# A change to a kernel

A Trainium2 kernel in raw Bass. Each change is traced through the code before it is run; then its result is given, and at the end why.

## The inputs

From the reference program:

~~~python
kernel_name = 'mk_vit_tower_d1_tok_img768_r4_1b4a77'
~~~

The reference program's inputs, by name, type and shape:

~~~text
x: float32 [32, 3, 96, 96]
L0_tok_W_repr: float32 [5, 3]
L0_tok_b_repr: float32 [5]
L0_tok_W_proj: float32 [5, 192, 256]
L0_tok_b_proj: float32 [5, 192]
L0_attn_W_qkv: float32 [2304, 192]
L0_attn_W_out: float32 [192, 768]
L0_ffn_gate_w: float32 [192, 8]
L0_ffn_gate_b: float32 [8]
L0_ffn_w1: float32 [8, 192, 768]
L0_ffn_b1: float32 [8, 768]
L0_ffn_w2: float32 [8, 768, 192]
L0_ffn_b2: float32 [8, 192]
~~~

## The kernel

This version passes the check below. Parts that the changes do not touch are left out, as marked.

~~~python
from contextlib import ExitStack
import numpy as np
import concourse.bass as bass
from concourse import mybir
ALU = mybir.AluOpType
ACT = mybir.ActivationFunctionType
AX = mybir.AxisListType
F32 = mybir.dt.float32
F32R = mybir.dt.float32r
FP16 = mybir.dt.float16
U32 = mybir.dt.uint32
I32 = mybir.dt.int32
IMAGES, CHANNELS, SIDE, PATCH = 32, 3, 96, 16
GRID = SIDE // PATCH
PER_IMAGE = GRID * GRID
TOKENS = IMAGES * PER_IMAGE
REPR, D = 5, 192
HEADS, DH = 12, 64
HD = HEADS * DH
EXPERTS, FF = 8, 768
P = 128
NB = 4
BT = TOKENS // NB
TT = 96
NT = BT // TT
KX = CHANNELS * PATCH * PATCH // P
DA, DB = 128, 64
PAIRS = HEADS // 2
GROUP = 2
GT = GROUP * PER_IMAGE
NU = BT // GT
HALF = 64
# ... lines 33 to 38 left out
SLOT = 128
FFT = (TOKENS + EXPERTS * (SLOT - 1)) // SLOT
MORE = FFT - EXPERTS
FCH = FF // P
UP = FF + FF // 2 + FCH
SPARE_ROW = TOKENS
FULL = TOKENS // SLOT
# ... lines 46 to 52 stand in the diff
OPENING = [("bias",)] + [("tok", t) for t in range(NT)] + [("xt", t) for t in range(NT)] + QK + VALUES
MIDDLE = ([("tok", t) for t in range(NT)] + [("xt", t) for t in range(NT)] + [("o", 0), ("o", 1)]
          + QK[0:2] + [("gt", 0)] + QK[2:3] + [("o", 2)] + QK[3:5] + [("gt", 1)] + QK[5:8] + [("gt", 2)] + QK[8:]
          + VALUES)
FINAL = [("o", 0), ("o", 1), ("gt", 0), ("o", 2), ("gt", 1), ("gt", 2)]
assert len(MIDDLE) % len(ACC) == 0
def product(key, b, opening=False):
    if opening:
        n, blocks = OPENING.index(key), 0
    elif isinstance(b, int) and b == NB - 1:
        n, blocks = len(OPENING) + FINAL.index(key), b
    else:
        n, blocks = len(OPENING) + MIDDLE.index(key), b
    return n % len(ACC), n // len(ACC) + blocks * (len(MIDDLE) // len(ACC))
# ... lines 67 to 76 left out
def build(nc, xT, w_proj, reps, b_proj, w_qkv, w_out, gate_w, gate_b, w1_b1, w2, b2, out):
    table = nc.dram_tensor("token_table", [TOKENS + 1, 2 * D], F32, kind="Internal").ap()
    with ExitStack() as ctx:
        def sb(name, shape, dt=F32):
            return ctx.enter_context(nc.sbuf_tensor(name, shape, dt))
# ... lines 82 to 90 left out
        def sem(name):
            return ctx.enter_context(nc.semaphore(name))
        psum = ctx.enter_context(nc.psum_tensor("psum", [P, 8, 512], F32))
# ... lines 94 to 104 left out
        bias = sb("bias", [TT, D])
        wq_in, wq_parts = sb_shared(("wq_in", [P, 4, 3 * HD], F32), ("wq_parts", [P, 4, 3 * HD], F32R))
        wqA_hi, wqA_lo, wqB = [wq_parts[:, i, :] for i in range(3)]
# ... lines 108 to 114 stand in the diff
        wp_last = w2s[:, :, :, :].rearrange("p e c d -> p (e c d)")[:, 0:2 * REPR * D].rearrange(
            "p (r h e) -> p r h e", r=REPR, h=2)
        ident = sb("ident", [P, P])
        ones = sb("ones", [P, TT])
        before = sb("before", [TT, TT], FP16)
        all1 = sb("all1", [TT, TT], FP16)
        minus_half = sb("minus_half", [TT, 1])
        iota_i = sb("iota_i", [TT, SLOT], I32)
        iota = sb("iota", [TT, SLOT])
        left_i = sb("left_i", [TT, NT], I32)
        left = sb("left", [TT, NT])
# ... lines 126 to 130 left out
        xnB_lo = xnB_lo2[0:DB, :]
        xnA_hi, xnB = xn_hi[:, 0, :], xn_hi[:, 1, :]
        qT = sb("qT", [P, PAIRS, BT])
        kT2 = sb("kT", [P, 2, PAIRS, BT])
# ... lines 135 to 137 left out
        oT = sb("oT", [P, PAIRS, BT])
        top = sb("top", [SPAN, 2, HEADS])
        total = sb("total", [SPAN, 2, HEADS])
# ... lines 141 to 155 stand in the diff
        over = sb("over", [TT, NT, FULL])
        nth = sb("nth", [TT, NB * NT])
        slot_f = sb("slot_f", [TT, NT])
        at_slot = sb("at_slot", [TT, NB * NT, SLOT], FP16)
        at_rank = sb("at_rank", [TT, NT, SLOT], FP16)
        in_first = sb("in_first", [TT, (NB - 1) * NT, EXPERTS], FP16)
        none = sb("none", [TT, NT])
        nth_more = sb("nth_more", [TT, NB * NT])
# ... lines 164 to 170 left out
        in_tile = sb("in_tile", [TT, NB * NT, MORE], FP16)
# ... lines 172 to 174 left out
        ids = sb("ids", [SLOT, FFT], U32)
# ... lines 176 to 195 left out
        wo_here = sem("wo_here")
# ... lines 197 to 200 left out
        free = [sem(f"acc_free{i}") for i in ACC]
# ... lines 202 to 204 left out
        small_full, small_free = sem("small_full"), sem("small_free")
# ... lines 206 to 208 left out
        ln_rstd = sem("ln_rstd")
        xn_ready = sem("xn_ready")
        xn_hi_ready = sem("xn_hi_ready")
        rows_ready = sem("rows_ready")
# ... lines 213 to 218 stand in the diff
        ids_full, ids_ready = sem("ids_full"), sem("ids_ready")
        dve_step = sem("dve_step")
        pool_step = sem("pool_step")
# ... lines 222 to 234 left out
        def acc(bank):
            return psum[:, ACC[bank], :]
        def taken(eng, slot):
            bank, before_it = slot
            eng.wait_ge(free[bank], before_it + 1)
        def all_taken(eng, keys, b, opening=False, following=None):
            last = {}
# ... lines 242 to 246 left out
        def complete(eng, slot):
            bank, before_it = slot
            eng.wait_ge(full[bank], before_it + 1)
# ... lines 250 to 258 left out
        def passed(name, eng):
            eng.sem_inc(waited[name], 1)
        block = ctx.enter_context(nc.Block())
        @block.sync
        def _(sp):
            sp.sem_inc(rows_sent, 16)
            sp.dma_start(wr_br[:, :], reps).then_inc(wp_here, 16)
            sp.dma_start(wp, w_proj).then_inc(wp_here, 16)
            sp.dma_start(xb[:, :, :], xT[0]).then_inc(x_here, 16)
            sp.dma_start(bp[:, :], b_proj).then_inc(br_here, 16)
            for i, cols in enumerate(WQ_PIECES):
                sp.dma_start(wqA_in[:, cols], w_qkv[0:DA, cols]).then_inc(wq_here[i], 16)
                sp.dma_start(wqB_in[0:DB, cols], w_qkv[DA:D, cols]).then_inc(wq_here[i], 16)
# ... lines 272 to 278 stand in the diff
                sp.wait_ge(xn_ready, NT * b)
                sp.dma_start(xb[:, :, :], xT[b]).then_inc(x_here, 16)
            load_x(1)
            sp.dma_start(w1s[:, :, :], w1_b1).then_inc(w1_here, 16)
            sp.dma_start(b2s[:, :, :], b2.partition_broadcast(P)).then_inc(b2_here, 16)
            def send_rows(b):
                sp.wait_ge(rows_ready, NT * b + NT + 1)
                sp.dma_start(table[b * BT:(b + 1) * BT, :].rearrange("(t p) d -> p t d", p=TT),
                             rows[:, :, :]).then_inc(rows_sent, 16)
            for b in range(NB - 1):
                if b + 2 < NB:
                    load_x(b + 2)
                send_rows(b)
                if b == 0:
                    sp.wait_ge(weff_ready[CHANNELS - 1], 1)
                    sp.dma_start(w2s[:, :, :, :], w2).then_inc(w2_here, 16)
        @block.tensor
        def _(pe):
            def into(slot):
                bank, before_it = slot
                pe.wait_ge(free[bank], before_it)
                return acc(bank)
            def tokens(t, slot):
                dst = into(slot)
                for k in range(KX):
                    mm = pe.matmul(dst[0:TT, 0:D], xb[:, k, t * TT:(t + 1) * TT], weff[:, k // 2, k % 2, :],
                                   start=(k == 0), stop=(k == KX - 1))
                mm.then_inc(full[slot[0]], 1)
            def turn_xn(t, slot, ready, src, col):
                dst = into(slot)
                pe.wait_ge(*ready)
                pe.transpose(dst[0:DA, 0:TT], src[:, t, col:col + DA], ident[0:TT, 0:TT])
                pe.transpose(dst[0:DB, TT:2 * TT], src[:, t, col + DA:col + D],
                             ident[0:TT, 0:TT]).then_inc(full[slot[0]], 1)
            def split_product(dst, parts):
                for i, (lhsT, rhs) in enumerate(parts):
                    mm = pe.matmul(dst, lhsT, rhs, start=(i == 0), stop=(i == len(parts) - 1))
                return mm
            def heads(which, c, slot):
                dst = into(slot)
                col = (0 if which == "q" else HD) + c * P
# ... lines 320 to 323 left out
            def values(g, f, slot):
                dst = into(slot)
                col = 2 * HD + f * (HD // 2)
# ... lines 327 to 332 left out
            def scores(g, b):
                pe.wait_ge(sc_free, NU * b + g + 1)
                for c in range(PAIRS):
                    for i in range(GROUP):
                        t0 = g * GT + i * PER_IMAGE
                        for k in range(2):
                            heads_ = slice(DH * k, DH * (k + 1))
                            mm = pe.matmul(psum[HALF * i:HALF * i + PER_IMAGE, SIDE_BANKS[k],
# ... lines 341 to 343 left out
                mm.then_inc(sc_full, 1)
            def turn_probs(g, b):
                pe.wait_ge(probs_ready, NU * b + g + 1)
                pe.wait_ge(tr_free, NU * b + g + 1)
                for j in range(HEADS):
                    for i in range(GROUP):
                        image = slice(HALF * i, HALF * i + PER_IMAGE)
                        cols = slice(j * PER_IMAGE, (j + 1) * PER_IMAGE)
                        mm = pe.matmul(psum[image, TR_BANK, cols], probs[image, g, cols], ident[image, image],
                                       start=True, stop=True)
                mm.then_inc(tr_full, 1)
            def attend(g, b):
                pe.wait_ge(tr_free, NU * b + g + 2)
                pe.wait_ge(av_free, NU * b + g + 1)
                for c in range(PAIRS):
                    for k in range(2):
                        col, j = (2 * c + k) * DH, k * PAIRS + c
                        for i in range(GROUP):
                            image = slice(HALF * i, HALF * i + PER_IMAGE)
                            at = (PAIRS + c) * PER_IMAGE
                            mm = pe.matmul(psum[DH * k:DH * (k + 1), SIDE_BANKS[i], at:at + PER_IMAGE],
                                           v[image, g, col:col + DH],
                                           probsT[image, g % 2, j * PER_IMAGE:(j + 1) * PER_IMAGE],
                                           start=True, stop=True)
                mm.then_inc(av_full, 1)
            def project(t, slot, b):
                dst = into(slot)
                pe.wait_ge(av_free, NU * b + (TT * (t + 1) - 1) // GT + 2)
                for c in range(PAIRS):
# ... lines 373 to 405 stand in the diff
                for i in range(t0, t1):
# ... lines 407 to 413 stand in the diff
            def keep_clock(n, bank):
                for _ in range(n):
                    pe.transpose(psum[:, bank, 0:P], ident[:, :], ident[:, :])
            pe.wait_ge(ident_ready, 1)
            keep_clock(32, SMALL_BANK)
            pe.wait_ge(wp_here, 32)
            slot = product(("bias",), 0, opening=True)
            dst = into(slot)
            for r in range(REPR):
                for i in range(2):
                    pe.matmul(dst[0:TT, 0:D], br[:, r:r + 1].to_broadcast([P, TT]), wp[:, i, r, :],
                              start=(r == 0 and i == 0), stop=False)
            pe.wait_ge(br_here, 16)
            pe.matmul(dst[0:TT, 0:D], ones[0:REPR, :], bp[:, :], start=False, stop=True).then_inc(full[slot[0]], 1)
            pe.wait_ge(x_here, 16)
            order = [0, 2, 1]
            for c in order:
                pe.wait_ge(weff_ready[c], 1)
                for t in range(NT):
                    slot = product(("tok", t), 0, opening=True)
                    dst = into(slot) if c == order[0] else acc(slot[0])
                    for i in range(2):
                        mm = pe.matmul(dst[0:TT, 0:D], xb[:, 2 * c + i, t * TT:(t + 1) * TT], weff[:, c, i, :],
                                       start=(c == order[0] and i == 0), stop=(c == order[-1] and i == 1))
                    if c == order[-1]:
                        mm.then_inc(full[slot[0]], 1)
# ... lines 440 to 444 left out
            for n, key in enumerate(QK):
# ... lines 446 to 448 left out
                heads(*key, product(key, 0, opening=True))
            for n, (_, g, f) in enumerate(VALUES):
                values(g, f, product(("v", g, f), 0, opening=True))
# ... lines 452 to 456 left out
                    turn_probs(0, 0)
                    scores(3, 0)
            def body(b, last):
# ... lines 460 to 466 stand in the diff
                def products(*keys):
                    for key in keys:
                        heads(*key, product(key, b))
# ... lines 470 to 472 left out
                if last:
# ... lines 474 to 478 left out
                    project_to(0)
                    attend(3, b)
                    project_to(1)
# ... lines 482 to 491 stand in the diff
                    turn_xn(t, product(("xt", t), b), (xn_ready, NT * b + NT + t + 1), xn, 0)
                pe.wait_ge(x_here, 16 * b + 32)
                tokens(0, product(("tok", 0), b))
                tokens(1, product(("tok", 1), b))
# ... lines 496 to 498 left out
                tokens(2, product(("tok", 2), b))
# ... lines 500 to 525 left out
                scores(2, b + 1)
                next_values((2, 1), (3, 0))
                turn_probs(0, b + 1)
                ranks(b)
# ... lines 530 to 550 stand in the diff
                pe.wait_ge(fx_ready, j)
                pe.transpose(dst[0:DA, 0:SLOT], xg[j % 4][:, D:D + DA], ident[:, :])
                pe.transpose(dst[0:DB, SLOT:2 * SLOT], xg[j % 4][:, D + DA:2 * D], ident[:, :]).then_inc(fxt_full, 1)
            def up(j, between=None):
                p2, w = j % 2, w1_of(j)
                if j >= EXPERTS:
                    pe.wait_ge(w1_ready, j - EXPERTS + 1)
                pe.wait_ge(fx_ready, j + 2)
                for c in range(FCH):
                    at = c // 2 * P
                    pe.matmul(psum[:, 2 * p2 + c % 2, at:at + SLOT], w[:, c * P:(c + 1) * P], fxA[p2],
                              start=(c < 2), stop=False)
                if between is not None:
                    between()
                for c in range(FCH):
                    at, half = c // 2 * P, slice(DB * (c % 2), DB * (c % 2 + 1))
                    mm = pe.matmul(psum[:, 2 * p2 + c % 2, at:at + SLOT], w[half, FF + at:FF + at + P],
                                   fxB[p2][half, :], start=False, stop=(c >= FCH - 2))
                mm.then_inc(up_full, 1)
            def down(j):
                if j < EXPERTS:
                    w = w2s[:, j:j + 1, :, :]
                else:
                    if j == EXPERTS:
                        pe.wait_ge(tiles_ready, 1)
                    e = pe.value_load(tile_expert[0:1, j - EXPERTS:j - EXPERTS + 1], min_val=0, max_val=EXPERTS - 1)
# ... lines 577 to 582 stand in the diff
                    mm = pe.matmul(psum[:, Y_BANKS[j % 2], 0:D], hidT[j % 2][:, c * P:(c + 1) * P],
# ... lines 584 to 590 stand in the diff
                if j + 2 < FFT:
                    turn_x(j + 2)
                down(j)
        @block.scalar
        def _(act):
            act.sem_inc(tr_free, 1)
            act.sem_inc(av_free, 1)
# ... lines 598 to 602 left out
            for i, cols in enumerate(WQ_PIECES):
                act.wait_ge(wq_here[i], 32)
                act.copy(wqA_hi[:, cols], wqA_in[:, cols]).then_inc(wq_hi_ready, 1)
                act.copy(wqB[0:DB, cols], wqB_in[0:DB, cols]).then_inc(wq_hi_ready, 1)
                if i == 0:
                    slot = product(("bias",), 0, opening=True)
                    complete(act, slot)
                    act.copy(bias[:, :], acc(slot[0])[0:TT, 0:D]).then_inc(free[slot[0]], 1)
# ... lines 611 to 619 left out
            def take_q(c, slot):
                complete(act, slot)
                act.copy(qT[:, c, :], acc(slot[0])[:, 0:BT]).then_inc(free[slot[0]], 1)
            def take_k(c, slot):
                complete(act, slot)
                act.copy(kT[:, c, :], acc(slot[0])[:, 0:BT]).then_inc(free[slot[0]], 1)
# ... lines 626 to 630 left out
            def take_v(g, f, slot):
                complete(act, slot)
                act.copy(v[0:SPAN, g, f * (HD // 2):(f + 1) * (HD // 2)],
                         acc(slot[0])[0:SPAN, 0:HD // 2]).then_inc(free[slot[0]], 1)
            def take_probs(g, b):
                act.wait_ge(tr_full, NU * b + g + 1)
                act.copy(probsT[:, g % 2, :], psum[0:SPAN, TR_BANK, 0:WIDTH]).then_inc(tr_free, 1)
# ... lines 638 to 644 left out
            for key in QK:
                take(*key, product(key, 0, opening=True))
            for n, (_, g, f) in enumerate(VALUES):
                take_v(g, f, product(("v", g, f), 0, opening=True))
# ... lines 649 to 652 left out
            def body(b, last):
                def next_values(*which):
                    for g, f in which:
                        take_v(g, f, product(("v", g, f), b))
# ... lines 657 to 664 stand in the diff
                        take(*key, product(key, b))
                if last:
                    for g in range(2):
                        take_probs(g + 1, b)
                        take_attended(g, b)
                    take_probs(3, b)
                    take_attended(2, b)
# ... lines 672 to 681 stand in the diff
                    take_attended(g, b)
                    take_xn_hi(g, product(("xt", g), b))
                take_attended(3, b)
# ... lines 685 to 706 left out
            def take_w1(j):
# ... lines 708 to 712 left out
                act.copy(w1_of(j), w1s[:, bass.ds(e, 1), :].rearrange("p o f -> p (o f)")).then_inc(w1_ready, 1)
# ... lines 714 to 727 left out
        def _(dve):
            steps = [0]
            def own(ins):
                ins.then_inc(dve_step, 1)
                steps[0] += 1
                dve.wait_ge(dve_step, steps[0])
            def layernorm_stats(src, kind, t):
                own(dve.bn_stats(stats[:, kind, t, :], src))
                passed("dve", dve)
                dve.bn_aggr(mv[:, kind, t, :], stats[:, kind, t, :]).then_inc(ln_stats, 1)
            def layernorm(dst, src, kind, t, n_before):
                dve.wait_ge(ln_rstd, n_before + 1)
                return dve.tensor_scalar(dst, src, mv[:, kind, t, 0:1], rstd[:, kind, t:t + 1],
                                         ALU.subtract, ALU.mult)
            def take_tokens(t, slot):
                complete(dve, slot)
                dve.tensor_tensor(h[:, t, :], acc(slot[0])[0:TT, 0:D], bias[:, :], ALU.add).then_inc(free[slot[0]], 1)
                taken(dve, slot)
                layernorm_stats(h[:, t, :], 0, t)
            def take_xn_lo(t, slot, n_before):
                dve.wait_ge(xn_hi_ready, n_before + 1)
                src = acc(slot[0])
                for col, images, n, at in PIECES[t]:
                    dve.tensor_tensor(in_images(xnA_lo, at, images, n), in_tile_of(src, col, images, n),
                                      in_images(xnA_hi, at, images, n), ALU.subtract)
                    ins = dve.tensor_tensor(in_images(xnB_lo, at, images, n),
                                            in_tile_of(src[0:DB, :], TT + col, images, n),
                                            in_images(xnB[0:DB, :], at, images, n), ALU.subtract)
                ins.then_inc(free[slot[0]], 1)
# ... lines 757 to 767 left out
            def soften(g, b):
                dve.wait_ge(sc_full, NU * b + g + 1)
                sc = psum[0:SPAN, SIDE_BANKS[0]:SIDE_BANKS[1] + 1, 0:WIDTH // 2].rearrange("p k (c n) -> p k c n", c=PAIRS)
                most = over_sides(top[:, g % 2, :])
                own(dve.tensor_reduce(most, sc, AX.X, ALU.max))
                dve.tensor_tensor(probs[:, g, :].rearrange("p (k c n) -> p k c n", k=2, c=PAIRS), sc,
                                  most.unsqueeze(3).to_broadcast([SPAN, 2, PAIRS, PER_IMAGE]),
                                  ALU.subtract).then_inc(sc_free, 1)
            def normalise(g, b):
                dve.wait_ge(exp_ready, NU * b + g + 1)
                ex = probs[:, g, :].rearrange("p (h n) -> p h n", h=HEADS)
                own(dve.tensor_reduce(total[:, g % 2, :], ex, AX.X, ALU.add))
# ... lines 780 to 790 stand in the diff
            dve.memset(xn_hi[:, :, :].bitcast(F32), 0.0)
            dve.memset(psum[:, SIDE_BANKS[0]:TR_BANK + 1, :], 0.0).then_inc(sc_free, 1)
            dve.wait_ge(wp_here, 32)
            for c in range(CHANNELS - 1):
                for r in range(REPR):
                    s = r * CHANNELS + c
                    if r == 0:
                        own(dve.tensor_scalar(weff[:, c, :, :], wp[:, :, r, :], wr[:, s:s + 1], None, ALU.mult))
                    else:
                        ins = dve.scalar_tensor_tensor(weff[:, c, :, :], wp[:, :, r, :], wr[:, s:s + 1],
                                                       weff[:, c, :, :], ALU.mult, ALU.add)
                        if r < REPR - 1:
                            own(ins)
                        else:
                            ins.then_inc(weff_ready[c], 1)
# ... lines 806 to 817 left out
            own(dve.tensor_copy(iota[:, :], iota_i[:, :]))
            dve.tensor_scalar(bounds[:, :], iota[:, 0:FULL + 1], float(SLOT), None, ALU.mult)
            dve.memset(filled[:, :], 0.0)
            own(dve.tensor_copy(left[:, :], left_i[:, :]))
            def soften_all(b):
                soften(0, b)
                soften(1, b)
                normalise(0, b)
                soften(2, b)
                normalise(1, b)
# ... lines 828 to 833 stand in the diff
                def take_o(t):
                    slot = product(("o", t), b)
                    complete(dve, slot)
                    dve.tensor_tensor(rows[:, t, 0:D], acc(slot[0])[0:TT, 0:D], hres[:, t, :],
                                      ALU.add).then_inc(free[slot[0]], 1)
                    taken(dve, slot)
# ... lines 840 to 862 stand in the diff
                    if b < NB - 1:
                        dve.tensor_tensor(filled[:, :], rk[0:TT, NT * EXPERTS:(NT + 1) * EXPERTS], filled[:, :],
                                          ALU.add).then_inc(small_free, 1)
                    own(dve.tensor_tensor(place[:, :, :], place[:, :, :], onehots[:, tiles, :], ALU.mult))
                    own(dve.tensor_reduce(rank[:, :], place[:, :, :], AX.X, ALU.add))
                def slots_at(dst, slots):
                    for t in range(NT):
                        ins = dve.tensor_scalar(dst[:, t, :], iota[:, :], slots[:, t:t + 1], left[:, t:t + 1],
                                                ALU.is_equal, ALU.mult)
                    return ins
                def tiles_of_tokens(b):
                    tiles = slice(b * NT, (b + 1) * NT)
# ... lines 875 to 880 left out
                def place_tokens(b):
                    tiles = slice(b * NT, (b + 1) * NT)
                    rank_tokens(b)
                    tiles_of_tokens(b)
                    dve.scalar_tensor_tensor(in_first[:, tiles, :], nth[:, tiles].unsqueeze(2).to_broadcast([TT, NT, EXPERTS]),
                                             0.0, onehots[:, tiles, :], ALU.is_equal, ALU.mult)
                    own(slots_at(at_slot[:, tiles, :], slot_f))
                    own(dve.tensor_scalar(left[:, :], left[:, :], -float(BT), None, ALU.add))
                if last:
                    normalise(3, b)
# ... lines 891 to 902 stand in the diff
                                      ALU.add).then_inc(ids_ready, 1)
                    slots_at(at_slot[:, b * NT:(b + 1) * NT, :], slot_f)
                    dve.wait_ge(totals_full, 1)
                    own(dve.tensor_tensor(filled[:, :], psum[0:TT, TOTALS_BANK, NT * EXPERTS:(NT + 1) * EXPERTS],
                                          filled[:, :], ALU.add))
                    return
                dve.wait_ge(hres_ready, b + 1)
                take_tokens(0, product(("tok", 0), b))
                normalise(3, b)
                take_tokens(1, product(("tok", 1), b))
                dve.wait_ge(rows_sent, 16 * b + 16)
                layernorm(xn[:, 0, :], h[:, 0, :], 0, 0, lns).then_inc(xn_ready, 1)
                take_tokens(2, product(("tok", 2), b))
                layernorm(xn[:, 1, :], h[:, 1, :], 0, 1, lns + 1).then_inc(xn_ready, 1)
                layernorm(xn[:, 2, :], h[:, 2, :], 0, 2, lns + 2).then_inc(xn_ready, 1)
                take_xn_lo(0, product(("xt", 0), b), NT * b + NT)
                take_xn_lo(1, product(("xt", 1), b), NT * b + NT + 1)
                if b > 0:
                    place_tokens(b - 1)
                take_xn_lo(2, product(("xt", 2), b), NT * b + NT + 2)
# ... lines 923 to 929 stand in the diff
            own(dve.tensor_tensor(steps9[:, :, :], filled[:, :].unsqueeze(2).to_broadcast([TT, EXPERTS, FULL - 1]),
                                  bounds[:, 1:FULL].unsqueeze(1).to_broadcast([TT, EXPERTS, FULL - 1]), ALU.is_gt))
            own(dve.tensor_reduce(ntile[:, :], steps9[:, :, :], AX.X, ALU.add))
            own(dve.tensor_tensor_scan(tend[:, :], ones[0:TT, 0:EXPERTS], ntile[:, :], 0.0, ALU.mult, ALU.add))
            own(dve.tensor_tensor(first[:, :], tend[:, :], ntile[:, :], ALU.subtract))
            own(dve.tensor_tensor(firsts[:, :, :], onehots[:, :, :],
                                  first[:, :].unsqueeze(1).to_broadcast([TT, NB * NT, EXPERTS]), ALU.mult))
            own(dve.tensor_reduce(tile_f[:, :], firsts[:, :, :], AX.X, ALU.add))
            own(dve.tensor_tensor(tile_f[:, :], tile_f[:, :], nth_more[:, :], ALU.add))
            dve.tensor_tensor(in_tile[:, :, :], iota[:, 0:MORE].unsqueeze(1).to_broadcast([TT, NB * NT, MORE]),
                              tile_f[:, :].unsqueeze(2).to_broadcast([TT, NB * NT, MORE]),
                              ALU.is_equal).then_inc(in_tile_ready, 1)
            own(dve.tensor_tensor(grid[:, :, :], tend[0:1, :].unsqueeze(1).to_broadcast([1, MORE, EXPERTS]),
                                  iota[0:1, 0:MORE].unsqueeze(2).to_broadcast([1, MORE, EXPERTS]), ALU.is_le))
# ... lines 944 to 952 stand in the diff
                dve.tensor_copy(fxA[j % 2], src[0:DA, 0:SLOT])
                for k in range(2):
                    cp = dve.tensor_copy(fxB[j % 2][k * DB:(k + 1) * DB, :], src[0:DB, SLOT:2 * SLOT])
# ... lines 956 to 963 left out
                dve.tensor_tensor(res[j % 4], xg[j % 4][:, 0:D], b2, ALU.add).then_inc(res_ready, 1)
            def finish(j):
                dve.wait_ge(down_full, j + 1)
                dve.wait_ge(res_ready, j + 1)
                dve.wait_ge(yo_free, j + 1)
                dve.tensor_tensor(yo[j % 4], psum[:, Y_BANKS[j % 2], 0:D], res[j % 4], ALU.add).then_inc(y_ready, 1)
# ... lines 970 to 975 stand in the diff
                finish(j)
        @block.gpsimd
        def _(pool):
            pools = [0]
            def own(ins):
                ins.then_inc(pool_step, 1)
                pools[0] += 1
                pool.wait_ge(pool_step, pools[0])
            pool.sem_inc(yo_free, 4)
            pool.memset(ones[:, :], 1.0)
# ... lines 986 to 995 left out
            for r in range(1, REPR):
                pool.wait_ge(scaled, r + 1)
                ins = pool.tensor_tensor(weff[:, CHANNELS - 1, :, :], wp_last[:, 0, :, :] if r == 1 else
# ... lines 999 to 1001 left out
                else:
                    ins.then_inc(weff_ready[CHANNELS - 1], 1)
            pool.affine_select(out=before[:, :], in_=before[:, :], compare_op=ALU.is_gt, fill=0.0, base=0,
                               pattern=[[1, TT]], channel_multiplier=-1).then_inc(consts_ready, 1)
            def inverse_std(kind, t, n_before, n_own):
                pool.wait_ge(ln_stats, n_before + 1)
                passed("pool", pool)
                pool.tensor_scalar(veps[:, kind, t:t + 1], mv[:, kind, t, 1:2], EPS, None,
                                   ALU.add).then_inc(pool_step, 1)
                pool.wait_ge(pool_step, n_own)
                pool.tensor_tensor(rstd[:, kind, t:t + 1], veps[:, kind, t:t + 1], minus_half[:, :],
                                   ALU.pow).then_inc(ln_rstd, 1)
# ... lines 1014 to 1016 left out
            def body(b, last):
# ... lines 1018 to 1021 left out
                after = lns + (0 if last else NT)
# ... lines 1023 to 1026 left out
            def keep_h(b):
                pool.wait_ge(xn_ready, NT * b + NT)
                pool.wait_ge(rows_ready, NT * b + 1)
                passed("pool", pool)
                pool.tensor_copy(hres[:, :, :], h[:, :, :]).then_inc(hres_ready, 1)
            keep_h(0)
            with pool.Fori(0, NB - 1) as b:
                body(b, False)
            pool.indirect_dma_start(out=xg[3][:, 0:D], out_offset=None, in_=b_proj,
                                    in_offset=bass.IndirectOffsetOnAxis(ap=ids[:, 0:1], axis=0)).then_inc(warm_here, 16)
# ... lines 1037 to 1043 stand in the diff
                    pool.wait_ge(res_ready, j - 3)
                if j == EXPERTS:
                    pool.wait_ge(ids_ready, 2)
                pool.indirect_dma_start(out=xg[j % 4], out_offset=None, in_=table,
                                        in_offset=bass.IndirectOffsetOnAxis(ap=ids[:, j:j + 1], axis=0)
# ... lines 1049 to 1051 left out
            for j in range(FFT):
                if j + 4 < FFT:
# ... lines 1054 to 1058 left out
                if j >= 2:
                    pool.wait_ge(out_sent[(j - 2) % 4], 16 * ((j - 2) // 4 + 1))
                    pool.sem_inc(yo_free, 1)
            for j in (FFT - 2, FFT - 1):
                pool.wait_ge(out_sent[j % 4], 16 * (j // 4 + 1))
def kernel(x, L0_tok_W_repr, L0_tok_b_repr, L0_tok_W_proj, L0_tok_b_proj, L0_attn_W_qkv, L0_attn_W_out,
# ... lines 1065 to 1068 left out
    per = IMAGES // NB
    arrays = {
        "xT": np.asarray(x).reshape(NB, per, CHANNELS, GRID, 2, half, GRID, PATCH)
        .transpose(0, 5, 7, 2, 4, 1, 3, 6).reshape(NB, P, KX, BT),
        "w_proj": np.asarray(L0_tok_W_proj).reshape(REPR, D, 2, P).transpose(3, 2, 0, 1),
        "reps": np.tile(np.r_[np.asarray(L0_tok_W_repr).reshape(-1), np.asarray(L0_tok_b_repr)], (P, 1)),
        "b_proj": np.asarray(L0_tok_b_proj),
# ... lines 1076 to 1082 stand in the diff
            .reshape(2 * DB, EXPERTS, FF // 2),
            np.asarray(L0_ffn_b1).reshape(EXPERTS, FCH, P).transpose(2, 0, 1)], axis=2),
        "w2": np.asarray(L0_ffn_w2).reshape(EXPERTS, FCH, P, D).transpose(2, 0, 1, 3),
        "b2": np.asarray(L0_ffn_b2),
# ... lines 1087 to 1089 left out
    for name in arrays:
        arrays[name] = np.ascontiguousarray(arrays[name])
# ... lines 1092 to 1096 left out
~~~

## The check

Each version is built for the chip and then run in the instruction-level simulator with its race detector on. The run must end, and the outputs must be finite and agree with the reference within bounds. A version can fail by a data race, a semaphore race, a deadlock, NaN or inf, wrong values, a read of memory that it has not written, or a refusal by the build. The simulator fills memory that was never written with NaN and refuses most reads of bytes that still belong to an earlier tile.

## Change 1, to the kernel above

~~~diff
--- before.py
+++ after.py
@@ -46,7 +46,7 @@
 WQ_PIECES = [slice(0, HD + 2 * P), slice(HD + 2 * P, 3 * HD)]
 ACC = [0, 1, 2, 3]
 SIDE_BANKS, TR_BANK, SMALL_BANK = (4, 5), 6, 7
-IDS_BANK, TOTALS_BANK, FX_BANKS, Y_BANKS = 4, 5, (7, 4), (5, 6)
+IDS_BANK, TOTALS_BANK, MORE_BANK, FX_BANKS, Y_BANKS = 4, 5, 6, (7, 4), (5, 6)
 QK = [("q", 0), ("k", 0), ("q", 1), ("k", 1)] + [("q", c) for c in range(2, PAIRS)] + [("k", c) for c in range(2, PAIRS)]
 QK_FIRST = 8
 VALUES = [("v", g, f) for g in range(NU) for f in range(2)]
@@ -108,7 +108,9 @@
         wqA_in, wqB_in = wq_in[:, 1, :], wq_in[:, 3, :]
         wo = sb("wo", [P, PAIRS, D])
         gwA = sb("gwA", [DA, EXPERTS])
-        gwB = sb("gwB", [DB + 1, EXPERTS])
+        gwB = sb("gwB", [DB, EXPERTS])
+        gate_bias = sb("gate_bias", [TT, EXPERTS])
+        minus_sum = sb("minus_sum", [TT, EXPERTS])
         w1s = sb("w1s", [P, EXPERTS, UP])
         w2s = sb("w2s", [P, EXPERTS, FCH, D])
         b2s = sb("b2s", [P, EXPERTS, D])
@@ -141,15 +143,18 @@
         share = sb("share", [SPAN, 2, HEADS])
         rows = sb("rows", [TT, NT, 2 * D])
         xn = rows[:, :, D:2 * D]
-        xn2A = sb("xn2A", [DA, BT])
-        xn2B = sb("xn2B", [DB + 1, BT])
+        xrA = sb("xrA", [DA, BT])
+        xrB = sb("xrB", [DB, BT])
         stats = sb("stats", [TT, 2, NT, 6])
         mv = sb("mv", [TT, 2, NT, 2])
         veps = sb("veps", [TT, 2, NT])
         rstd = sb("rstd", [TT, 2, NT])
-        lgmax = sb("lgmax", [TT, NT, 8])
-        lgidx = sb("lgidx", [TT, NT, 8], U32)
+        lg = sb("lg", [TT, NT, EXPERTS])
+        lgmax = sb("lgmax", [TT, NT])
+        order = sb("order", [TT, EXPERTS])
+        level = sb("level", [TT, NT, EXPERTS])
         chosen = sb("chosen", [TT, NT])
+        last_ids = sb("last_ids", [TT, NT, EXPERTS], FP16)
         onehots = sb("onehots", [TT, NB * NT, EXPERTS], FP16)
         place = sb("place", [TT, NT, EXPERTS])
         rank = sb("rank", [TT, NT])
@@ -213,6 +218,7 @@
         hres_ready = sem("hres_ready")
         onehot_ready = sem("onehot_ready")
         rows_sent = sem("rows_sent")
+        gate_full, sums_full = sem("gate_full"), sem("sums_full")
         at_rank_ready, totals_full = sem("at_rank_ready"), sem("totals_full")
         warm_here = sem("warm_here")
         in_tile_ready = sem("in_tile_ready")
@@ -272,7 +278,7 @@
             sp.dma_start(wo[:, :, :], w_out).then_inc(wo_here, 16)
             sp.dma_start(gwA[:, :], gate_w[0:DA, :]).then_inc(wo_here, 16)
             sp.dma_start(gwB[0:DB, :], gate_w[DA:D, :]).then_inc(wo_here, 16)
-            sp.dma_start(gwB[DB:DB + 1, :], gate_b).then_inc(wo_here, 16)
+            sp.dma_start(gate_bias[:, :], gate_b.partition_broadcast(TT)).then_inc(wo_here, 16)
             sp.wait_ge(consts_ready, 1)
             sp.dma_start(table[SPARE_ROW:SPARE_ROW + 1, :], zeros[:, :]).then_inc(inits_out, 16)
             def load_x(b):
@@ -373,33 +379,32 @@
                     mm = pe.matmul(dst[0:TT, 0:D], oT[:, c, t * TT:(t + 1) * TT], wo[:, c, :],
                                    start=(c == 0), stop=(c == PAIRS - 1))
                 mm.then_inc(full[slot[0]], 1)
+            def gate_bank(b, t):
+                return TOTALS_BANK if b == NB - 1 and t == NT - 1 else SMALL_BANK
             def gate(b, t0=0, t1=NT):
-                dst = psum[:, SMALL_BANK, :]
                 if t0 == 0:
                     pe.wait_ge(small_free, 2 * b + 1)
                 for t in range(t0, t1):
+                    dst = psum[0:TT, gate_bank(b, t), t * EXPERTS:(t + 1) * EXPERTS]
                     taken(pe, product(("gt", t), b))
-                    pe.matmul(dst[0:TT, t * EXPERTS:(t + 1) * EXPERTS], xn2A[:, t * TT:(t + 1) * TT], gwA[:, :],
-                              start=True, stop=False)
-                    mm = pe.matmul(dst[0:TT, t * EXPERTS:(t + 1) * EXPERTS], xn2B[:, t * TT:(t + 1) * TT], gwB[:, :],
-                                   start=False, stop=True)
-                if t1 == NT:
-                    mm.then_inc(small_full, 1)
+                    pe.matmul(dst, xrA[:, t * TT:(t + 1) * TT], gwA[:, :], start=True, stop=False)
+                    mm = pe.matmul(dst, xrB[:, t * TT:(t + 1) * TT], gwB[:, :], start=False, stop=True)
+                mm.then_inc(gate_full, 1)
             def ranks(b):
                 pe.wait_ge(small_free, 2 * b + 2)
                 pe.wait_ge(onehot_ready, b + 1)
-                dst, tiles = psum[:, SMALL_BANK, :], [onehots[:, b * NT + t, :] for t in range(NT)]
+                dst, tiles = psum[0:TT, SMALL_BANK, :], [onehots[:, b * NT + t, :] for t in range(NT)]
                 for t in range(NT):
                     col = t * EXPERTS
                     for e in range(t):
-                        pe.matmul(dst[0:TT, col:col + EXPERTS], all1[:, :], tiles[e], start=(e == 0), stop=False)
-                    mm = pe.matmul(dst[0:TT, col:col + EXPERTS], before[:, :], tiles[t], start=(t == 0), stop=True)
+                        pe.matmul(dst[:, col:col + EXPERTS], all1[:, :], tiles[e], start=(e == 0), stop=False)
+                    mm = pe.matmul(dst[:, col:col + EXPERTS], before[:, :], tiles[t], start=(t == 0), stop=True)
                 if b == NB - 1:
                     mm.then_inc(small_full, 1)
-                    dst = psum[:, TOTALS_BANK, :]
+                    dst = psum[0:TT, TOTALS_BANK, :]
                 col = NT * EXPERTS
                 for t in range(NT):
-                    mm = pe.matmul(dst[0:TT, col:col + EXPERTS], all1[:, :], tiles[t],
+                    mm = pe.matmul(dst[:, col:col + EXPERTS], all1[:, :], tiles[t],
                                    start=(t == 0), stop=(t == NT - 1))
                 mm.then_inc(totals_full if b == NB - 1 else small_full, 1)
             def first_lists(t0, t1):
@@ -407,7 +412,7 @@
                     known = i < (NB - 1) * NT
                     mm = pe.matmul(psum[:, IDS_BANK, 0:EXPERTS],
                                    at_slot[:, i, :] if known else at_rank[:, i - (NB - 1) * NT, :],
-                                   in_first[:, i, :] if known else onehots[:, i, :],
+                                   in_first[:, i, :] if known else last_ids[:, i - (NB - 1) * NT, :],
                                    start=(i == 0), stop=(i == NB * NT - 1))
                 if t1 == NB * NT:
                     mm.then_inc(ids_full, 1)
@@ -460,7 +465,7 @@
                 def project_to(t):
                     project(t, product(("o", t), b), b)
                 def turn_rows(t):
-                    turn_xn(t, product(("gt", t), b), (rows_ready, NT * b + t + 2), rows, D)
+                    turn_xn(t, product(("gt", t), b), (free[product(("o", t), b)[0]], product(("o", t), b)[1] + 1), rows, 0)
                 def next_values(*which):
                     for g, f in which:
                         values(g, f, product(("v", g, f), b))
@@ -482,10 +487,11 @@
                     turn_rows(0)
                     project_to(2)
                     turn_rows(1)
-                    gate(b, 0, 2)
                     first_lists(0, (NB - 1) * NT)
                     turn_rows(2)
+                    gate(b, 0, 2)
                     gate(b, 2)
+                    keep_clock(10, TR_BANK)
                     ranks(b)
                     return
                 def turn_tokens(t):
@@ -530,21 +536,25 @@
                 scores(3, b + 1)
                 next_values((3, 1))
             pe.wait_ge(wo_here, 64)
+            pe.matmul(psum[0:TT, SMALL_BANK, 0:EXPERTS], ones[:, :], gwA[:, :], start=True, stop=False)
+            pe.matmul(psum[0:TT, SMALL_BANK, 0:EXPERTS], ones[0:DB, :], gwB[:, :], start=False,
+                      stop=True).then_inc(sums_full, 1)
             for b in range(NB - 1):
                 body(b, False)
             body(NB - 1, True)
-            keep_clock(8, TR_BANK)
+            keep_clock(6, TR_BANK)
             pe.wait_ge(at_rank_ready, 1)
             first_lists((NB - 1) * NT, NB * NT)
-            pe.wait_ge(in_tile_ready, 1)
-            pe.wait_ge(ids_ready, 1)
-            for i in range(NB * NT):
-                mm = pe.matmul(psum[:, IDS_BANK, 0:MORE], at_slot[:, i, :], in_tile[:, i, :],
-                               start=(i == 0), stop=(i == NB * NT - 1))
-            mm.then_inc(ids_full, 1)
             pe.wait_ge(w1_here, 16)
             pe.wait_ge(w2_here, 16)
-            keep_clock(8, TR_BANK)
+            keep_clock(28, TR_BANK)
+            def more_lists():
+                turn_x(1)
+                pe.wait_ge(in_tile_ready, 1)
+                for i in range(NB * NT):
+                    mm = pe.matmul(psum[:, MORE_BANK, 0:MORE], at_slot[:, i, :], in_tile[:, i, :],
+                                   start=(i == 0), stop=(i == NB * NT - 1))
+                mm.then_inc(ids_full, 1)
             def turn_x(j):
                 dst = psum[:, FX_BANKS[j % 2], :]
                 pe.wait_ge(xg_here[j % 4], 16 * (j // 4 + 1))
@@ -577,6 +587,8 @@
                     w = w2s[:, bass.ds(e, 1), :, :]
                 if j > 0:
                     pe.wait_ge(y_ready, j)
+                if j == MORE_BANK - Y_BANKS[0]:
+                    pe.wait_ge(ids_ready, 2)
                 for c in range(FCH):
                     if c % 2 == 0:
                         pe.wait_ge(hid_ready, FCH // 2 * j + c // 2 + 1)
@@ -584,7 +596,7 @@
                                    w[:, :, c, :], start=(c == 0), stop=(c == FCH - 1))
                 mm.then_inc(down_full, 1)
             turn_x(0)
-            up(0, lambda: turn_x(1))
+            up(0, more_lists)
             for j in range(FFT):
                 if j + 1 < FFT:
                     up(j + 1)
@@ -657,8 +669,8 @@
                 def take_rows(t):
                     slot = product(("gt", t), b)
                     complete(act, slot)
-                    act.copy(xn2A[:, t * TT:(t + 1) * TT], acc(slot[0])[:, 0:TT])
-                    act.copy(xn2B[0:DB, t * TT:(t + 1) * TT],
+                    act.copy(xrA[:, t * TT:(t + 1) * TT], acc(slot[0])[:, 0:TT])
+                    act.copy(xrB[0:DB, t * TT:(t + 1) * TT],
                              acc(slot[0])[0:DB, TT:2 * TT]).then_inc(free[slot[0]], 1)
                 def heads(*keys):
                     for key in keys:
@@ -672,10 +684,11 @@
                     take_attended(3, b)
                     take_rows(0)
                     take_rows(1)
-                    act.wait_ge(rows_ready, NT * b + NT + 1)
-                    act.dma_start(table[b * BT:(b + 1) * BT, :].rearrange("(t p) d -> p t d", p=TT),
-                                  rows[:, :, :]).then_inc(rows_sent, 16)
                     take_rows(2)
+                    for t0, t1 in ((0, 2), (2, NT)):
+                        act.wait_ge(rows_ready, NT * b + t1 + 1)
+                        act.dma_start(table[b * BT + t0 * TT:b * BT + t1 * TT, :].rearrange("(t p) d -> p t d", p=TT),
+                                      rows[:, t0:t1, :]).then_inc(rows_sent, 16)
                     return
                 for g in range(3):
                     take_probs(g + 1, b)
@@ -780,11 +793,9 @@
                 own(dve.reciprocal(share[:, g % 2, :], total[:, g % 2, :]))
                 dve.tensor_tensor(ex, ex, share[:, g % 2, :].unsqueeze(2).to_broadcast([SPAN, HEADS, PER_IMAGE]),
                                   ALU.mult).then_inc(probs_ready, 1)
-            dve.sem_inc(small_free, 1)
             dve.sem_inc(rows_ready, 1)
             dve.sem_inc(fx_ready, 1)
             dve.sem_inc(y_ready, 1)
-            dve.memset(xn2B[DB:DB + 1, :], 1.0)
             dve.memset(xnB_lo2[DB:2 * DB, :].bitcast(F32), 0.0)
             dve.memset(xnB_lo2[0:DB, :].bitcast(F32), 0.0)
             dve.memset(xnA_lo.bitcast(F32), 0.0)
@@ -828,6 +839,11 @@
                 normalise(2, b)
                 soften(3, b)
             soften_all(0)
+            dve.wait_ge(wo_here, 64)
+            dve.wait_ge(sums_full, 1)
+            dve.tensor_scalar(order[:, :], iota[:, 0:EXPERTS], -1.0, float(EXPERTS), ALU.mult, ALU.add)
+            own(dve.tensor_scalar(minus_sum[:, :], psum[0:TT, SMALL_BANK, 0:EXPERTS], -1.0, None, ALU.mult))
+            dve.sem_inc(small_free, 1)
             def body(b, last):
                 lns = NT + b * 2 * NT
                 after = lns + (0 if last else NT)
@@ -840,23 +856,29 @@
                     layernorm_stats(rows[:, t, 0:D], 1, t)
                 def finish_row(t):
                     layernorm(rows[:, t, D:2 * D], rows[:, t, 0:D], 1, t, after + t).then_inc(rows_ready, 1)
-                def choose_experts():
-                    dve.wait_ge(small_full, 2 * b + 1)
-                    lg = psum[0:TT, SMALL_BANK, 0:NT * EXPERTS].rearrange("p (t e) -> p t e", t=NT)
-                    for t in range(NT):
-                        ins = dve.max(lgmax[:, t, :], lg[:, t, :])
+                def logits(t, n_gates):
+                    dve.wait_ge(gate_full, n_gates)
+                    dve.wait_ge(ln_rstd, after + t + 1)
+                    bank = TOTALS_BANK if last and t == NT - 1 else SMALL_BANK
+                    own(dve.scalar_tensor_tensor(lg[:, t, :], minus_sum[:, :], mv[:, 1, t, 0:1],
+                                                 psum[0:TT, bank, t * EXPERTS:(t + 1) * EXPERTS], ALU.mult, ALU.add))
+                    return dve.scalar_tensor_tensor(lg[:, t, :], lg[:, t, :], rstd[:, 1, t:t + 1], gate_bias[:, :],
+                                                    ALU.mult, ALU.add)
+                def all_experts(a):
+                    return a.unsqueeze(2).to_broadcast([TT, NT, EXPERTS])
+                def choose_experts(ins):
                     own(ins)
-                    passed("dve", dve)
-                    for t in range(NT):
-                        ins = dve.max_index(lgidx[:, t, :], lgmax[:, t, :], lg[:, t, :])
-                    ins.then_inc(small_free, 1)
-                    dve.wait_ge(small_free, 2 * b + 2)
-                    own(dve.tensor_copy(chosen[:, :], lgidx[:, :, 0]))
-                    dve.tensor_tensor(onehots[:, b * NT:(b + 1) * NT, :], iota[:, 0:EXPERTS].unsqueeze(1).to_broadcast([TT, NT, EXPERTS]),
-                                      chosen[:, :].unsqueeze(2).to_broadcast([TT, NT, EXPERTS]),
-                                      ALU.is_equal).then_inc(onehot_ready, 1)
+                    dve.sem_inc(small_free, 1)
+                    own(dve.tensor_reduce(lgmax[:, :], lg[:, :, :], AX.X, ALU.max))
+                    own(dve.tensor_tensor(level[:, :, :], lg[:, :, :], all_experts(lgmax[:, :]), ALU.is_equal))
+                    own(dve.tensor_tensor(level[:, :, :], level[:, :, :],
+                                          order[:, :].unsqueeze(1).to_broadcast([TT, NT, EXPERTS]), ALU.mult))
+                    own(dve.tensor_reduce(chosen[:, :], level[:, :, :], AX.X, ALU.max))
+                    own(dve.tensor_tensor(onehots[:, b * NT:(b + 1) * NT, :], level[:, :, :], all_experts(chosen[:, :]),
+                                          ALU.is_equal))
+                    dve.sem_inc(onehot_ready, 1)
                 def rank_tokens(b):
-                    dve.wait_ge(small_full, 2 * b + 2)
+                    dve.wait_ge(small_full, b + 1)
                     rk, tiles = psum[:, SMALL_BANK, :], slice(b * NT, (b + 1) * NT)
                     own(dve.tensor_tensor(place[:, :, :], rk[0:TT, 0:NT * EXPERTS].rearrange("p (t e) -> p t e", t=NT),
                                           filled[:, :].unsqueeze(1).to_broadcast([TT, NT, EXPERTS]), ALU.add))
@@ -891,12 +913,20 @@
                     place_tokens(b - 1)
                     dve.wait_ge(hres_ready, NB)
                     dve.wait_ge(rows_sent, 16 * b + 16)
+                    take_o(0)
+                    finish_row(0)
+                    take_o(1)
+                    take_o(2)
+                    finish_row(1)
                     for t in range(NT):
-                        take_o(t)
-                        finish_row(t)
-                    choose_experts()
+                        ins = logits(t, NB + t // 2)
+                    choose_experts(ins)
+                    finish_row(2)
+                    dve.tensor_tensor(last_ids[:, :, :], onehots[:, b * NT:(b + 1) * NT, :], all_experts(left[:, :]), ALU.mult)
                     rank_tokens(b)
-                    slots_at(at_rank, rank).then_inc(at_rank_ready, 1)
+                    dve.tensor_tensor(at_rank[:, :, :], iota[:, :].unsqueeze(1).to_broadcast([TT, NT, SLOT]),
+                                      rank[:, :].unsqueeze(2).to_broadcast([TT, NT, SLOT]),
+                                      ALU.is_equal).then_inc(at_rank_ready, 1)
                     tiles_of_tokens(b)
                     dve.wait_ge(ids_full, 1)
                     dve.tensor_scalar(ids[:, 0:EXPERTS], psum[:, IDS_BANK, 0:EXPERTS], -1.0, float(TOKENS), ALU.mult,
@@ -923,7 +953,9 @@
                 for t in range(NT):
                     take_o(t)
                     finish_row(t)
-                choose_experts()
+                for t in range(NT):
+                    ins = logits(t, b + 1)
+                choose_experts(ins)
                 soften_all(b + 1)
             for b in range(NB):
                 body(b, b == NB - 1)
@@ -944,9 +976,6 @@
             own(dve.tensor_reduce(te[:, :], grid[:, :, :], AX.X, ALU.add))
             own(dve.tensor_scalar(te[:, :], te[:, :], float(EXPERTS - 1), None, ALU.min))
             dve.tensor_copy(tile_expert[:, :], te[:, :]).then_inc(tiles_ready, 1)
-            dve.wait_ge(ids_full, 2)
-            dve.tensor_scalar(ids[:, EXPERTS:FFT], psum[:, IDS_BANK, 0:MORE], -1.0, float(TOKENS), ALU.mult,
-                              ALU.add).then_inc(ids_ready, 1)
             def take_x(j):
                 src = psum[:, FX_BANKS[j % 2], :]
                 dve.wait_ge(fxt_full, j + 1)
@@ -970,6 +999,9 @@
             dve.wait_ge(b2_here, 16)
             take_x(0)
             take_x(1)
+            dve.wait_ge(ids_full, 2)
+            dve.tensor_scalar(ids[:, EXPERTS:FFT], psum[:, MORE_BANK, 0:MORE], -1.0, float(TOKENS), ALU.mult,
+                              ALU.add).then_inc(ids_ready, 1)
             for j in range(FFT):
                 if j + 2 < FFT:
                     take_x(j + 2)
@@ -1037,7 +1069,7 @@
             pool.wait_ge(warm_here, 16)
             body(NB - 1, True)
             pool.wait_ge(inits_out, 16)
-            pool.wait_ge(rows_sent, 16 * NB + 16)
+            pool.wait_ge(rows_sent, 16 * NB + 32)
             pool.wait_ge(ids_ready, 1)
             def gather(j):
                 if j >= 4:
@@ -1076,7 +1108,7 @@
         "w_qkv": np.asarray(L0_attn_W_qkv).T,
         "w_out": np.asarray(L0_attn_W_out).T.reshape(PAIRS, P, D).transpose(1, 0, 2),
         "gate_w": np.asarray(L0_ffn_gate_w),
-        "gate_b": np.asarray(L0_ffn_gate_b).reshape(1, EXPERTS),
+        "gate_b": np.asarray(L0_ffn_gate_b),
         "w1_b1": np.concatenate([
             np.asarray(L0_ffn_w1)[:, 0:DA].transpose(1, 0, 2),
             np.asarray(L0_ffn_w1)[:, DA:D].reshape(EXPERTS, DB, FCH // 2, 2, P).transpose(3, 1, 0, 2, 4)
~~~

### Trace

1. Hunks in order.
- Constants: MORE_BANK = 6.
- Tensors: gwB loses its bias row; gate_bias and minus_sum [96, 8] are new. xn2A/xn2B become xrA/xrB (64 rows in B). lg, order, level and last_ids are new, lgmax shrinks, lgidx goes.
- Semaphores: gate_full, sums_full.
- SP: gate_bias is loaded by broadcast under wo_here.
- PE gate: bank 5 for the last tile of the last block, and gate_full in place of small_full. ranks is only resliced. first_lists takes last_ids.
- PE turn_rows: transposes rows columns 0:D behind free of the "o" slot. The last body is reordered, with keep_clock on bank 6.
- PE: column sums into bank 7 before the blocks; in the tail, more_lists into bank 6 inside up(0), and down(1) waits ids_ready 2.
- ACT: xrA/xrB copies, and two table stores in the last body.
- DVE: the initial small_free moves behind minus_sum; logits, choose_experts and the last body are rewritten; the second ids write moves after take_x(1).
- Pool: rows_sent wait becomes 16*NB + 32. Host: gate_b is one-dimensional.

2. Arithmetic of the gate. The sums matmul gives sum_d g[d,e] on all 96 partitions: `ones[:, :]` has 128 rows against gwA, and `ones[0:DB, :]` 64 rows against gwB. minus_sum negates it. logits forms minus_sum*mean + x·g, then times rstd plus gate_bias. That equals the normalised row's product plus bias. rows 0:D is now the transposed source, so x is not normalised twice. Operands are fp32, with one PSUM tensor input per instruction and all starts at partition 0. Legal and equal.

3. Argmax. level = (lg == max) * (8 - e), chosen = max of level, onehot = (level == chosen). Losers hold 0 while chosen is at least 1. On a tie the lowest index wins, so each row gets exactly one 1.

4. Who writes the new operands first? gate_bias: four DMAs on wo_here make 64, and DVE executes `dve.wait_ge(wo_here, 64)` before body(0). order comes from iota, which an own() has finished, and its write precedes several own waits before any read. minus_sum is under own. `order` inside the tensor block is that function's local list, so the names do not meet. last_ids is written in the last body before the instruction that raises at_rank_ready, and PE waits for that before reading it. Lines 806-817 are left out, but iota itself is printed.

5. Does DVE's wait on sums_full hang? DVE reaches it after soften_all(0), which needs scores(0..3, 0) and the probabilities' exp. The printed `scores(3, 0)` stands before `pe.wait_ge(wo_here, 64)` on PE, so PE does not need minus_sum to issue it. PE's first need of small_free is gate(0). No cycle.

6. small_free by number. After minus_sum: 1. Each choose_experts adds 1, and each rank_tokens with b < 3 adds 1. gate(0) waits 1; ranks(0) waits 2, met by choose in body 0. gate(1) waits 3, met by rank_tokens(0) in place_tokens(0) of body 1. gate(3) waits 7 = 1 + 3 + 3; ranks(3) waits 8, after choose(3). All increments are DVE's.

7. small_full now rises only in ranks. Blocks 0, 1 and 2 give 1, 2, 3; block 3 raises it to 4 before the totals. rank_tokens waits b + 1. gate_full: 1, 2, 3 for blocks 0..2 against `logits(t, b + 1)`; the last block gives 4 (tiles 0, 1) and 5 (tile 2) against NB + t // 2 = 4, 4, 5. These agree.

8. Bank conflict in the last block? DVE can read bank 7 after gate_full 4 while PE runs gate(b, 2), but that writes bank 5, columns 16:24. Bank 5 also held attend's output. `project_to(2)` waits av_free NU*b + 287 // 72 + 2 = NU*b + 5, so ACT has finished taking all four groups. The totals go to bank 5 only after onehot_ready 4, which follows DVE's logits reads. keep_clock on bank 6 comes after attend(3), whose tr_free wait covers ACT's last copy of the probabilities. The PSUM page's bank by quadrant rule in the Trainium skill is kept by these waits.

9. The bank 4 accumulation opened by `first_lists(0, 9)` stays open through gate (7, 5), keep_clock (6) and ranks (7, 5). No start falls in bank 4 before first_lists(9, 12). That page warns a second start would clear the first group's bits; none does. The last of its inputs at_slot and in_first come from place_tokens(2), issued on DVE before take_o(0). PE has passed turn_rows(1), which waits for take_o(1). Ordered, though the old gate wait moved.

10. turn_rows. The wait is free of the "o" bank at count + 1, raised by the DVE add that writes rows[:, t, 0:D]. In the last block o0, o1, gt0, o2, gt1, gt2 get n = 27..32, banks 3, 0, 1, 2, 3, 0; PE issues in that order. gt1 needs o0 freed and gt2 needs o1 freed, both early in DVE's list. The next block's take_o overwrites rows only after DVE passed gate_full, which follows the transposes. xrA is rewritten by ACT only after later transposes that PE issues behind the former gate.

11. Last body as a possible cycle. DVE: o0, row 0, o1, o2, row 1, logits. PE needs o0 for turn_rows(0), o1 for turn_rows(1), o2 for turn_rows(2), then gates behind ACT's take_rows. ACT now takes all three before waiting on rows_ready, so no gate waits on a store. rows_ready is 10 on entry; the stores wait 12 and 13, met by finish_row(1) and finish_row(2). finish_row(2) touches rows tile 2 only, outside the first store's `rows[:, 0:2, :]`. The Pool lines 1018-1021 and 1023-1026 are left out; from other engines the printed inverse_std needs only ln_stats.

12. rows_sent: 16 + 3*16 + 2*16 = 96 = 16*NB + 32. Pool waits for the full total; the DMA page warns that when two DMAs in flight share a semaphore, a wait for a lower count can pass before the earlier one has fully landed.

13. rank lists. at_rank is now 0/1 and last_ids = onehot * left, so their product equals the old left-weighted one. left is at most 1152, exact in fp16. left is stable: its last decrement is an own in place_tokens(2).

14. Tail. PE: turn_x(0), up(0) first half, turn_x(1), wait in_tile_ready, bank 6 matmuls, ids_full 2, second half. DVE gives in_tile_ready before take_x(0); take_x(1) needs turn_x(1), issued before more_lists' wait; then DVE waits ids_full 2. Lines 956-963 of take_x are left out. turn_x(1) overwrites bank 4 after xg_here, which follows ids_ready 1, hence after DVE's read. Bank 6's next writer is down(1): `if j == MORE_BANK - Y_BANKS[0]` is j == 1 and waits ids_ready 2, after DVE's read. Pool's gather(8) waits ids_ready 2, raised before the finish loop, so no cycle.

15. The removed `passed("dve", dve)` in choose_experts lowers waited["dve"]; the printed lines show no wait on it, and lines 250-257 are left out. Space grows by about 156 bytes per partition; the total cannot be formed.

16. Weighing: no count or order breaks. The riskiest access is MORE_BANK shared with Y_BANKS[1], closed by `pe.wait_ge(ids_ready, 2)` in down(1). What remains open is the unseen `waited` lines and the SBUF total. The forecast is a pass.

Verdict before the run: it passes the check (chance of passing: 87 in 100).

### Result

The version passed the check.

## Why change 1 passed

A near version deadlocked:

~~~text
DeadlockException: Deadlock detected!
simulate(): machine quiescent with 18 timeline(s) still parked — deadlock:
  core 0 I-1192: parked on SemWait { wait: SyncWait { sync_type: semaphore, id: 116, ant_name: Some("acc_free0"), wait_mode: sem_ge_imm, wait_value: Some(17), wait_reg: None }, receive_overhead_ns: 12 }
  core 0 I-3275: parked on SemWait { wait: SyncWait { sync_type: semaphore, id: 115, ant_name: Some("acc_full3"), wait_mode: sem_ge_reg, wait_value: None, wait_reg: Some("Activation_tmp_3263") }, receive_overhead_ns: 8 }
[cut]
~~~

From that version to this one:

~~~diff
--- before.py
+++ after.py
@@ -879,5 +879,5 @@
                     dve.sem_inc(onehot_ready, 1)
                 def rank_tokens(b):
-                    dve.wait_ge(small_full, 2 * b + 2)
+                    dve.wait_ge(small_full, b + 1)
                     rk, tiles = psum[:, SMALL_BANK, :], slice(b * NT, (b + 1) * NT)
                     own(dve.tensor_tensor(place[:, :, :], rk[0:TT, 0:NT * EXPERTS].rearrange("p (t e) -> p t e", t=NT),
~~~

The change moves the gate's signal from `small_full` to `gate_full`. `small_full` therefore rises once per block, in `ranks`, instead of twice. The line that keeps this right is `dve.wait_ge(small_full, b + 1)`: ranks(0), (1), (2) and (3) bring the count to 1, 2, 3 and 4.

The near version kept `2 * b + 2`. In body 1, place_tokens(0) then waits for 2 while only ranks(0) has counted. ranks(1) needs onehot_ready 2, which DVE raises in choose_experts later in that same body. The two wait on each other.

The message fits. DVE stands before `take_xn_lo(2, ...)`. The slot of ("xt", 2) in body 1 is n = 27 + 5 = 32, bank 0, before_it 8 + 8 = 16, so its release is what would make acc_free0 17. I-1192 is parked on exactly that value; likely it is PE. The ACT wait on acc_full3 is likely for ("q", 0), n = 35, bank 3. The message cut shows no DVE wait, so the pairing with `small_full` is read from the code. The deciding rule also comes from the code: a wait's target must not exceed the increments that can precede it.

The trace in hindsight. The forecast was right. Step 7 decided it: blocks 0, 1 and 2 give 1, 2 and 3, block 3 gives 4, and `rank_tokens waits b + 1`; the recount agrees. It did not follow what the old target would do, and step 16 ranked MORE_BANK as riskier, where the near version in fact fell on step 7's count. 

Steps 5, 11, 14 and 15 touch left-out lines and say so or rest on printed waits. The pass settles step 15's doubts about `waited` and space for the build and simulator, and steps 5, 11 and 14 as to deadlock there; chip behaviour is not run.

To carry over. When a change moves one of two increments off a semaphore, recount every remaining wait on it for each loop trip, and check whether a target left too high needs an increment that the waiting engine itself must later enable.
